# A change to a kernel

A Trainium2 kernel in raw Bass. Each change is traced through the code before it is run; then its result is given, and at the end why.

## The inputs

The reference program's inputs, by name, type and shape:

~~~text
L0_attn_x: float32 [16, 256, 128]
L0_attn_Wq: float32 [128, 128]
L0_attn_Wk: float32 [128, 128]
L0_attn_Wv: float32 [128, 128]
L0_attn_Wp: float32 [128, 128]
L0_attn_bp: float32 [128]
L0_attn_conv_w: float32 [128, 3]
L0_attn_conv_b: float32 [128]
L0_ffn_router_w: float32 [128, 8]
L0_ffn_router_b: float32 [8]
L0_ffn_gate_w: float32 [8, 128, 344]
L0_ffn_up_w: float32 [8, 128, 344]
L0_ffn_down_w: float32 [8, 344, 128]
L0_ffn_sh_gate_w: float32 [128, 344]
L0_ffn_sh_up_w: float32 [128, 344]
L0_ffn_sh_down_w: float32 [344, 128]
~~~

## The kernel

This version passes the check below. Parts that the changes do not touch are left out, as marked.

~~~python
from contextlib import ExitStack
import numpy as np
import concourse.bass as bass
from concourse import mybir
F32 = mybir.dt.float32
F32R = mybir.dt.float32r
I32 = mybir.dt.int32
ALU = mybir.AluOpType
# ... lines 9 to 14 stand in the diff
        self.n, self.k, self.r, self.least = n, k, r, least
    def past(self, depth):
        if isinstance(self.n, int):
            return self.n >= depth
        assert self.least >= depth
        return True
def pipeline(eng, total, lag, ring, step, between=None, loop=True, peeled=1):
    def at(s, r, k, least):
        def turn(d):
            if isinstance(s, int):
                n = s - d
                return Turn(n, n % ring, n // ring, n) if 0 <= n < total else None
            return Turn(s - d, (k - d) % ring, r + (k - d) // ring, least - d)
        return turn
    for s in range(peeled * ring if loop else total):
        step(at(s, 0, s % ring, s))
        if between and s == 0:
            between()
    if loop:
        with eng.Fori(peeled, total // ring) as r:
            for k in range(ring):
                step(at(r * ring + k, r, k, peeled * ring + k))
# ... lines 37 to 48 stand in the diff
    NT = B * S // P
    G = 4
    NG = NT // G
    GT = G * P
    BG = GT // S
    TB = S // P
    HEADS = 16
    HD = D // HEADS
    E, _, F = gate_w.shape
    FC = [P, P, F - 2 * P]
# ... lines 59 to 64 stand in the diff
    EPS = 1e-5
    assert D == P and len(FC) == 3 and 0 < FC[2] <= P and TILES % 8 == 0
    with ExitStack() as ctx:
        def sb(name, shape, dt=F32):
            return ctx.enter_context(nc.sbuf_tensor(name, shape, dt))
        def sem(name):
            return ctx.enter_context(nc.semaphore(name))
        acc = sb("acc", [P, NT, D])
        rec = sb("rec", [P, NT, REC])
        xT = sb("xT", [P, NT * P])
        W = sb("W", [P, E + 1, WCOLS], F32R)
        stage = sb("stage", [P, 2, GU + NC * P])
        split = sb("split", [P, 8192], F32R)
        work = sb("work", [P, 8392])
        ident = sb("ident", [P, P])
        head_rows = sb("head_rows", [P, HEADS])
        head_block = sb("head_block", [P, HEADS, HD])
        before = sb("before", [P, P])
# ... lines 83 to 86 left out
        router_sb = sb("router_sb", [P, E])
        rbias = sb("rbias", [P, E])
        bpb = sb("bpb", [P, D])
        cw = sb("cw", [P, 3])
        cb = sb("cb", [P, 1])
        pad = sb("pad", [P, REC])
# ... lines 93 to 98 stand in the diff
        tile_no = sb("tile_no", [P, TILES])
        mv = sb("mv", [P, NT, 2])
        small = sb("small", [P, 14, NT])
        cols = sb("cols", [P, 6, E])
# ... lines 103 to 109 stand in the diff
                n = int(np.prod(shape))
                v = base[:, at[0]:at[0] + n]
                at[0] += n
# ... lines 113 to 118 left out
        qT = take(2, GT)
# ... lines 120 to 129 left out
        L = take(NT, E)
        ex = take(NT, E)
        first = take(NT, E)
        second = take(NT, E)
        chosen = take(NT, E)
        L2 = take(NT, E)
        tmp = take(NT, E)
        upto = take(E, NT)
# ... lines 138 to 144 stand in the diff
        y_s = take(G, D)
        take = area(work)
        FP = NC * P
# ... lines 148 to 150 left out
        y_buf = take(4, D)
        xs = stage[:, :, :].rearrange("p a b -> p (a b)")[:, 0:8 * REC].rearrange("p (t w) -> p t w", w=REC)
        take = area(split)
        xh_s = take(2, GT)
        xl_s = take(2, GT)
# ... lines 156 to 158 left out
        xh_e = take(2, D)
# ... lines 160 to 165 left out
        def w_down(e):
            return W[:, e, 2 * GU:WCOLS].rearrange("p (c w) -> p c w", c=NC)
        PS = ctx.enter_context(nc.psum_tensor("PS", [P, 8, 512], F32))
        kv_psum = PS[:, 1:3, :].rearrange("p b (t w) -> p (b t) w", w=2 * D)
        consts_in = sem("consts_in")
        x_in = [sem(f"x_in{j}") for j in range(NG)]
        pool_const = sem("pool_const")
        masks_ready = sem("masks_ready")
        pad_ready = sem("pad_ready")
        slots_cleared = sem("slots_cleared")
# ... lines 176 to 181 stand in the diff
        xn_ready = sem("xn_ready")
# ... lines 183 to 192 stand in the diff
        counts_mm = sem("counts_mm")
        routed = sem("routed")
        tiles_ready = sem("tiles_ready")
        spread = sem("spread")
# ... lines 197 to 217 left out
        sh_xh = sem("sh_xh")
        sh_xl = sem("sh_xl")
        sh_gu_mm = sem("sh_gu_mm")
# ... lines 221 to 224 left out
        sh_y_mm = sem("sh_y_mm")
        sh_y_act = sem("sh_y_act")
        sh_step = sem("sh_step")
        sh_added = sem("sh_added")
        h_clear = sem("h_clear")
        xs_in = [sem(f"xs_in{j}") for j in range(2)]
        ex_xT_mm = sem("ex_xT_mm")
        ex_xh = sem("ex_xh")
        ex_xl = sem("ex_xl")
        ex_gu_mm = sem("ex_gu_mm")
# ... lines 235 to 241 left out
        meta_step = sem("meta_step")
        meta_ready = sem("meta_ready")
        ex_y = sem("ex_y")
        sends = sem("sends")
        sp_loads = sem("sp_loads")
        act_holds = sem("act_holds")
        y_sent = [sem(f"y_sent{j}") for j in range(4)]
        pair_in = [sem(f"pair_in{j}") for j in range(4)]
        fin_step = sem("fin_step")
        fin_ready = sem("fin_ready")
# ... lines 252 to 256 left out
        N_CONST = 8
        @block.sync
        def _(sp):
            for g in range(NG):
                sp.dma_start(acc[:, G * g:G * g + G, :], x_rows[:, G * g:G * g + G, :]).then_inc(x_in[g], 16)
            def load_weights(gate, up, down, k):
                sp.dma_start(stage[:, k, 0:F], gate).then_inc(stage_in[k], 16)
                sp.dma_start(stage[:, k, F:GU], up).then_inc(stage_in[k], 16)
                d = stage[:, k, GU:].rearrange("p (c w) -> p c w", c=NC)
                sp.dma_start(d[:, 0:2, :], down[0:2 * P, :].rearrange("(c p) w -> p c w", p=P)).then_inc(stage_in[k], 16)
                sp.dma_start(d[0:FC[2], 2, :], down[2 * P:F, :]).then_inc(stage_in[k], 16)
            sp.wait_ge(stage_clear, 1)
            load_weights(sh_gate_w, sh_up_w, sh_down_w, 0)
            load_weights(gate_w[0], up_w[0], down_w[0], 1)
            sp.wait_ge(pad_ready, 1)
            sp.dma_start(slot_rows, pad[:, :].unsqueeze(1).to_broadcast([P, TILES, REC])).then_inc(slots_cleared, 16)
            for e in range(1, E):
                sp.wait_ge(w_split, e)
                load_weights(gate_w[e], up_w[e], down_w[e], (e + 1) % 2)
            sp.wait_ge(w_split, E + 1)
            sp.wait_ge(spread, 16 * 2 * NT)
            def xs_load(turn):
                t = turn(0)
                if t.past(2):
                    sp.wait_ge(ex_xT_mm, 4 * t.n - 4)
                    sp.sem_inc(sp_loads, 1)
                    sp.wait_ge(meta_ready, t.n - 1)
                    sp.sem_inc(sp_loads, 1)
                sp.dma_start(xs[:, 4 * t.k:4 * t.k + 4, :],
                             slot_rows[:, bass.ds(t.n * 4, 4), :]).then_inc(xs_in[t.k], 16)
            pipeline(sp, TILES // 4, 0, 2, xs_load)
            for j in range(4):
                sp.wait_ge(y_sent[j], 16 * TILES // 4)
            pair = pair_out.rearrange("(t p) d -> p t d", p=P)
            Q = NT // 4
# ... lines 292 to 298 stand in the diff
                sp.dma_start(out_rows[:, j * Q:(j + 1) * Q, :], acc[:, j * Q:(j + 1) * Q, :]).then_inc(stored, 16)
            sp.wait_ge(stored, 64)
        @block.gpsimd
        def _(pool):
            c = Chain(pool, pool_const)
            pool.memset(stage[:, :, GU + 2 * P:], 0.0).then_inc(stage_clear, 1)
# ... lines 305 to 314 stand in the diff
                                      base=0, pattern=[[-HD, HEADS]], channel_multiplier=1))
            c.link(pool.affine_select(out=head_rows[:, :], in_=head_rows[:, :], compare_op=ALU.is_ge, fill=0.0,
                                      base=HD - 1, pattern=[[HD, HEADS]], channel_multiplier=-1))
            pool.tensor_copy(head_block[:, :, :], head_rows[:, :].unsqueeze(2).to_broadcast([P, HEADS, HD]))
            c.link(pool.memset(before[:, :], 1.0))
            c.link(pool.affine_select(out=before[:, :], in_=before[:, :], compare_op=ALU.is_gt, fill=0.0,
                                      base=0, pattern=[[1, P]], channel_multiplier=-1))
            c.link(pool.memset(same_expert[:, :, :], 1.0))
# ... lines 323 to 359 stand in the diff
            pe.wait_ge(consts_in, 16 * N_CONST)
            def norm_step(turn):
                if t := turn(0):
                    pe.wait_ge(xn_ready, t.n + 1)
# ... lines 364 to 384 stand in the diff
                nc.tensor.matmul(PS[:, 6, 0:NT * E], before[:, :], m, start=True, stop=True)
                nc.tensor.matmul(PS[:, 6, NT * E:2 * NT * E], ones[:, :], m, start=True, stop=True).then_inc(counts_mm, 1)
            def attention_step(turn):
# ... lines 388 to 426 left out
                if t := turn(2):
                    pe.wait_ge(at_ready, t.n + 1)
                    if t.past(1):
                        pe.wait_ge(proj_added, t.n)
                    for j in range(G):
                        m = nc.tensor.matmul(PS[:, 7, j * D:(j + 1) * D], atT[:, t.k, j * P:(j + 1) * P], wp_sb[:, :],
# ... lines 433 to 439 stand in the diff
                nc.tensor.matmul(out_ap, lh, rl, start=False, stop=False)
                return nc.tensor.matmul(out_ap, ll, rh, start=False, stop=True)
            def shared_step(turn):
                gu, y = turn(1), turn(2)
                for c in range(NC):
                    if gu:
                        par = (gu.k + c) % 2
                        if c == 0:
                            pe.wait_ge(sh_xl, gu.n + 1)
                        if gu.past(1) or c >= 2:
                            pe.wait_ge(sh_h, gu.n * NC + c - 1)
                        for which in range(2):
                            a = which * F + c * P
                            m = products(PS[0:FC[c], 2 * which + par, :],
# ... lines 454 to 463 stand in the diff
                        m.then_inc(sh_y_mm, 1)
            def down(out_ap, wd, hidden):
                for c in range(NC):
                    nc.tensor.matmul(out_ap, hidden(c, 0), wd[0:FC[c], c, :], start=(c == 0), stop=False)
                    m = nc.tensor.matmul(out_ap[:, 0:D], hidden(c, 1), wd[0:FC[c], c, 0:P],
                                         start=False, stop=(c == NC - 1))
# ... lines 470 to 475 stand in the diff
                    tile_expert[0:1, bass.ds(first, 4)], engines=(mybir.EngineType.PE,), min_val=0, max_val=E - 1,
                    skip_runtime_bounds_check_because="a count of seven comparisons")[1])
            known = {}
            def expert_step(turn):
                if t := turn(1):
                    if t.k == 7:
# ... lines 482 to 487 stand in the diff
                        pe.wait_ge(ex_h, t.n - 1)
                    p = t.k % 2
                    g, u = PS[:, p, 0:F], PS[:, 2 + p, 0:F]
                    nc.tensor.matmul(g, xh_e[:, p, :], w[:, 0:F], start=True, stop=False)
                    nc.tensor.matmul(g, xh_e[:, p, :], w[:, GU:GU + F], start=False, stop=False)
                    nc.tensor.matmul(u, xh_e[:, p, :], w[:, F:GU], start=True, stop=False)
# ... lines 494 to 505 stand in the diff
                        pe.wait_ge(ex_hl, t.n - 1)
                    p = t.k % 2
                    for c in range(NC):
                        m = nc.tensor.transpose(PS[:, 4 + p, c * P:(c + 1) * P], h_e[:, p, c * P:(c + 1) * P], ident[:, :])
                    m.then_inc(ex_hT_mm, 1)
                if t := turn(3):
                    wd = W[:, bass.ds(known[t.k], 1), 2 * GU:WCOLS].rearrange("p e (c w) -> p (e c) w", c=NC)
                    pe.wait_ge(ex_hl, t.n + 1)
                    if t.past(1):
                        pe.wait_ge(ex_y, t.n)
# ... lines 516 to 520 left out
        def _(act):
            for dst, src in ((wq_sb, wqT), (wkv_sb, wkvT), (wp_sb, wpT), (cw, conv_w), (router_sb, router_w)):
                act.dma_start(dst[:, :], src).then_inc(consts_in, 16)
# ... lines 524 to 543 stand in the diff
                    if t.past(2):
                        act.wait_ge(num_mm, t.n - 1)
                    nc.scalar.activation(qT[:, t.k, :], PS[:, 0, :], ACT.Relu, scale=-1.0).then_inc(act_step, 1)
                    act.wait_ge(act_step, 2 * t.n + 1)
                    nc.scalar.activation(qT[:, t.k, :], qT[:, t.k, :], ACT.Exp, scale=-1.0).then_inc(q_act, 1)
# ... lines 549 to 553 left out
                    nc.scalar.copy(vb[:, t.k * G:(t.k + 1) * G, 0:D], kv_psum[:, :, D:2 * D]).then_inc(v_act, 1)
                    act.wait_ge(act_step, 2 * t.n + 2)
                    nc.scalar.activation(kk, kk, ACT.Exp, scale=-1.0).then_inc(k_act, 1)
                if t := turn(0):
                    act.dma_start(xr[:, t.k, :], xT[:, bass.ds(t.n * GT, GT)]).then_inc(xr_in[t.k], 16)
                if t := turn(1):
                    if t.past(2):
                        act.wait_ge(at_ready, t.n - 1)
                        act.sem_inc(act_holds, 1)
                    nc.scalar.activation(loc[:, t.k, :], xT[:, bass.ds(t.n * GT, GT)], ACT.Identity,
                                         bias=cb[:, 0:1], scale=cw[:, 1:2]).then_inc(loc_act, 1)
# ... lines 565 to 578 stand in the diff
                        act.wait_ge(sh_gu_mm, m + 1)
# ... lines 580 to 612 stand in the diff
                    if t.past(2):
                        act.wait_ge(ex_y_mm, t.n - 1)
                    nc.scalar.copy(hh_e[:, p, :], PS[:, 4 + p, 0:FP]).then_inc(ex_hh, 1)
                if t := turn(3):
                    p = t.k % 2
                    act.wait_ge(ex_y_mm, t.n + 1)
                    act.wait_ge(meta_ready, 2 * t.r + t.k // 4 + 1)
                    if t.past(2):
                        act.wait_ge(ex_y, t.n - 1)
                    nc.scalar.activation(y_half[:, p, :], PS[:, 7, P:2 * P], ACT.Copy,
                                         scale=wslot[:, t.k:t.k + 1]).then_inc(ex_y_act, 1)
            pipeline(act, TILES, 3, 8, expert_step)
        @block.vector
        def _(dve):
# ... lines 627 to 636 left out
            veps, std, r, t1, t2, rstd = (small[:, i, :] for i in range(6))
            c.link(V.tensor_scalar(veps, mv[:, :, 1], EPS, None, ALU.add))
            assert c.n == NORM_VAR
            dve.wait_ge(std_ready, 1)
            c.link(V.reciprocal(r, std))
            c.link(V.tensor_tensor(t1, r, r, ALU.mult))
# ... lines 643 to 660 stand in the diff
            c.link(V.tensor_tensor(L, PS[:, 4, 0:NT * E].rearrange("p (t e) -> p t e", e=E), by_expert(rbias[:, :]), ALU.add))
            c.link(V.tensor_reduce(m1, L, AX.X, ALU.max))
# ... lines 663 to 684 stand in the diff
            c.link(V.tensor_tensor(w2, p2, t2, ALU.mult))
            c.link(V.tensor_tensor(t1, i1, i2, ALU.is_lt))
# ... lines 687 to 696 stand in the diff
            c.link(V.tensor_tensor_scan(upto.rearrange(flat), same_expert[:, :, :].rearrange(flat),
                                        totals.rearrange(flat), 0.0, ALU.mult, ALU.add))
            n_tiles, ends, base = cols[:, 0, :], cols[:, 1, :], cols[:, 2, :]
# ... lines 700 to 708 left out
            c.link(V.tensor_tensor(pos, PS[:, 6, 0:NT * E].rearrange("p (t e) -> p t e", e=E),
                                   upto.rearrange("p e t -> p t e"), ALU.add))
            c.link(V.tensor_tensor(pos, pos, chosen, ALU.mult))
# ... lines 712 to 727 stand in the diff
            def attention_step(turn):
                if t := turn(1):
                    dve.wait_ge(loc_act, t.n + 1)
                    l3 = loc[:, t.k, :].rearrange(seq, s=S)
                    x3 = xT[:, bass.ds(t.n * GT, GT)].rearrange(seq, s=S)
                    V.scalar_tensor_tensor(l3[:, :, 1:S], x3[:, :, 0:S - 1], cw[:, 0:1], l3[:, :, 1:S],
                                           ALU.mult, ALU.add).then_inc(conv_step, 1)
                    dve.wait_ge(conv_step, t.n + 1)
                    V.scalar_tensor_tensor(l3[:, :, 0:S - 1], x3[:, :, 1:S], cw[:, 2:3], l3[:, :, 0:S - 1],
                                           ALU.mult, ALU.add).then_inc(loc_ready, 1)
                if t := turn(0):
                    dve.wait_ge(q_act, t.n + 1)
                    V.scalar_tensor_tensor(qT[:, t.k, :], PS[:, 0, :], 0.0, qT[:, t.k, :],
                                           ALU.max, ALU.add).then_inc(q_ready, 1)
                if t := turn(1):
# ... lines 743 to 749 left out
                    V.tensor_tensor(km[:, :, D:D + HEADS], st[:, :, D:D + 1].to_broadcast([P, BG, HEADS]),
                                    head_rows[:, :].unsqueeze(1).to_broadcast([P, BG, HEADS]), ALU.mult).then_inc(kvm_ready, 1)
                if t := turn(2):
# ... lines 753 to 756 left out
                    V.tensor_tensor(atT[:, t.k, :], PS[:, 6, :], loc[:, t.k, :], ALU.add).then_inc(at_ready, 1)
                if t := turn(0):
                    dve.wait_ge(k_act, t.n + 1)
                    kk = kb[:, t.k * G:(t.k + 1) * G, :]
                    V.scalar_tensor_tensor(kk, kv_psum[:, :, 0:D], 0.0, kk, ALU.max, ALU.add).then_inc(k_ready, 1)
                if t := turn(1):
# ... lines 763 to 767 left out
                    V.reciprocal(rden, den).then_inc(num_step, 1)
# ... lines 769 to 777 left out
                if t := turn(2):
                    dve.wait_ge(proj_mm, t.n + 1)
# ... lines 780 to 791 stand in the diff
                        dve.wait_ge(sh_silu, m + 1)
# ... lines 793 to 832 stand in the diff
                    p = t.k % 2
                    V.tensor_tensor(xl_e[:, p, :], PS[:, 6, 0:P], xh_e[:, p, :].bitcast(F32),
                                    ALU.subtract).then_inc(ex_xl, 1)
                if t := turn(1):
# ... lines 837 to 840 left out
                    V.tensor_tensor(h_e[:, p, 0:F], PS[:, 2 + p, 0:F], silu_e[:, p, :], ALU.mult).then_inc(ex_h, 1)
                if t := turn(2):
                    p = t.k % 2
                    dve.wait_ge(ex_hh, t.n + 1)
                    V.tensor_tensor(hl_e[:, p, :], PS[:, 4 + p, 0:FP], hh_e[:, p, :].bitcast(F32),
# ... lines 846 to 853 stand in the diff
                    V.scalar_tensor_tensor(y_buf[:, t.k % 4, :], PS[:, 7, 0:P],
                                           wslot[:, t.k:t.k + 1], y_half[:, p, :], ALU.mult, ALU.add).then_inc(ex_y, 1)
            pipeline(dve, TILES, 3, 8, expert_step)
            Q = NT // 4
            for j in range(4):
                dve.wait_ge(pair_in[j], 32)
                a = acc[:, j * Q:(j + 1) * Q, :]
# ... lines 861 to 867 stand in the diff
def kernel(**inputs):
    import concourse.bacc as bacc
# ... lines 870 to 872 left out
    def dram(name, a):
        a = np.ascontiguousarray(a)
        arrays[name] = a
        return nc.dram_tensor(name, a.shape, mybir.dt.from_np(a.dtype), kind="ExternalInput").ap()
# ... lines 877 to 884 left out
    slots = nc.dram_tensor("slots", (n_slots, d + 4), F32, kind="Internal").ap()
    pair_out = nc.dram_tensor("pair_out", (2 * tokens + n_slots, d), F32, kind="Internal").ap()
# ... lines 887 to 889 left out
~~~

## The check

Each version is built for the chip and then run in the instruction-level simulator with its race detector on. The run must end, and the outputs must be finite and agree with the reference within bounds. A version can fail by a data race, a semaphore race, a deadlock, NaN or inf, wrong values, a read of memory that it has not written, or a refusal by the build. The simulator fills memory that was never written with NaN and refuses most reads of bytes that still belong to an earlier tile.

## Change 1, to the kernel above

~~~diff
--- before.py
+++ after.py
@@ -9,6 +9,7 @@
 ACT = mybir.ActivationFunctionType
 AX = mybir.AxisListType
 P = 128
+BY_ACT = [0, 1, 4, 5]
 NORM_VAR = 3
 class Turn:
     def __init__(self, n, k, r, least):
@@ -37,12 +38,14 @@
     for s in range(total, total + lag):
         step(at(s, 0, s % ring, s))
 class Chain:
-    def __init__(self, eng, sem, start=0):
-        self.eng, self.sem, self.n = eng, sem, start
+    def __init__(self, eng, sem, start=0, hold=None):
+        self.eng, self.sem, self.n, self.hold = eng, sem, start, hold
     def link(self, ins):
         self.n = self.n + 1
         ins.then_inc(self.sem, 1)
         self.eng.wait_ge(self.sem, self.n)
+        if self.hold is not None:
+            self.eng.sem_inc(self.hold, 1)
 def build(nc, x, wqT, wkvT, wpT, bp, conv_w, conv_b, router_w, router_b,
           gate_w, up_w, down_w, sh_gate_w, sh_up_w, sh_down_w, out, slots, pair_out):
     B, S, D = x.shape
@@ -59,6 +62,7 @@
     NC = len(FC)
     TILES = NT * 2 + E
     REC = D + 4
+    LOW, ROW, HIGH = slice(0, 2 + D), slice(2, 2 + D), slice(2, REC)
     GU = 2 * F
     WCOLS = 2 * GU + NC * 2 * P
     TOK = NT * P
@@ -93,6 +97,8 @@
         slot_id = sb("slot_id", [P, TILES])
         same_expert = sb("same_expert", [P, E, NT])
         expert_id = sb("expert_id", [P, E])
+        expert_id_up = sb("expert_id_up", [P, E])
+        tile_ends = sb("tile_ends", [P, 2, TILES])
         tile_expert = sb("tile_expert", [P, TILES], I32)
         slot_lo = sb("slot_lo", [P, NT], I32)
         slot_hi = sb("slot_hi", [P, NT], I32)
@@ -103,7 +109,7 @@
         counts_i = sb("counts_i", [P, 2, E], I32)
         dest = sb("dest", [P, 8], I32)
         wslot = sb("wslot", [P, 8])
-        meta = sb("meta", [P, 6, 4])
+        meta = sb("meta", [P, 4, 4])
         def area(base):
             at = [0]
             def take(*shape):
@@ -138,7 +144,6 @@
         pos = first
         totals = second.rearrange("p t e -> p (t e)").rearrange("p (e t) -> p e t", e=E)
         stats = work[:, routing_at:routing_at + NT * 6].rearrange("p (t s) -> p t s", s=6)
-        lgT = qT[0:E, :, :]
         take = area(work)
         silu_s = take(2, GT)
         h_s = take(2, GT)
@@ -176,6 +181,7 @@
         stage_in = [sem(f"stage_in{j}") for j in range(2)]
         stage_clear = sem("stage_clear")
         w_high = sem("w_high")
+        w_high_act = sem("w_high_act")
         w_split = sem("w_split")
         ln_step = sem("ln_step")
         std_ready = sem("std_ready")
@@ -183,10 +189,9 @@
         bias_added = sem("bias_added")
         xT_mm = sem("xT_mm")
         xT_out = sem("xT_out")
-        lg_mm = sem("lg_mm")
-        lg_out = sem("lg_out")
         logits_mm = sem("logits_mm")
         rt_step = sem("rt_step")
+        tile_step = sem("tile_step")
         shifted = sem("shifted")
         exp_ready = sem("exp_ready")
         chosen_ready = sem("chosen_ready")
@@ -292,7 +297,7 @@
             for j in range(4):
                 sp.dma_start(xT[:, j * Q * P:(j + 1) * Q * P].rearrange("p (t d) -> p t d", d=D),
                              pair[:, j * Q:(j + 1) * Q, :]).then_inc(pair_in[j], 16)
-                sp.dma_start(rec[:, j * Q:(j + 1) * Q, 0:D],
+                sp.dma_start(rec[:, j * Q:(j + 1) * Q, ROW],
                              pair[:, NT + j * Q:NT + (j + 1) * Q, :]).then_inc(pair_in[j], 16)
             for j in range(4):
                 sp.wait_ge(fin_ready, j + 1)
@@ -305,10 +310,11 @@
             c.link(pool.memset(ident[:, :], 0.0))
             c.link(pool.affine_select(out=ident[:, :], in_=ident[:, :], compare_op=ALU.not_equal, fill=1.0,
                                       base=0, pattern=[[-1, P]], channel_multiplier=1))
-            c.link(pool.memset(pad[:, 0:D], 0.0))
-            c.link(pool.memset(pad[:, D:D + 1], float(2 * TOK)))
-            c.link(pool.memset(pad[:, D + 1:D + 2], -1.0))
-            pool.memset(pad[:, D + 2:REC], 0.0).then_inc(pad_ready, 1)
+            c.link(pool.memset(pad[:, ROW], 0.0))
+            for i in (0, REC - 2):
+                c.link(pool.memset(pad[:, i:i + 1], float(TOK)))
+                c.link(pool.memset(pad[:, i + 1:i + 2], 0.0))
+            pool.sem_inc(pad_ready, 1)
             pool.memset(ones[:, :], 1.0)
             c.link(pool.memset(head_rows[:, :], 1.0))
             c.link(pool.affine_select(out=head_rows[:, :], in_=head_rows[:, :], compare_op=ALU.is_ge, fill=0.0,
@@ -323,37 +329,60 @@
             pool.memset(same_expert[:, :, 0:1], 0.0)
             exact = {"allow_small_or_imprecise_dtypes": True}
             pool.iota(expert_id[:, :], [[1, E]], base=0, channel_multiplier=0, **exact)
+            pool.iota(expert_id_up[:, :], [[1, E]], base=E, channel_multiplier=0, **exact)
             pool.iota(tile_no[:, :], [[1, TILES]], base=0, channel_multiplier=0, **exact)
             pool.iota(slot_id[:, :], [[P, TILES]], base=0, channel_multiplier=1, **exact)
             pool.memset(vb[:, :, D:D + 1], 1.0)
-            pool.iota(rec[:, :, D], [[P, NT]], base=0, channel_multiplier=1, **exact).then_inc(masks_ready, 1)
+            pool.iota(rec[:, :, 0], [[P, NT]], base=-TOK, channel_multiplier=1, **exact)
+            pool.iota(rec[:, :, REC - 2], [[P, NT]], base=0, channel_multiplier=1, **exact).then_inc(masks_ready, 1)
+            by_pool = 0
             for n in range(E + 1):
+                if n == 4:
+                    pool.wait_ge(consts_in, 16 * N_CONST)
+                    pool.wait_ge(xn_ready, NG)
+                    pool.tensor_tensor(acc[:, :, :], acc[:, :, :], bpb[:, :].unsqueeze(1).to_broadcast([P, NT, D]),
+                                       ALU.add).then_inc(bias_added, 1)
                 k, e = n % 2, (n - 1) % (E + 1)
                 pool.wait_ge(stage_in[k], 64 * (n // 2 + 1))
                 d, d_in = w_down(e), stage[:, k, GU:].rearrange("p (c w) -> p c w", c=NC)
-                pool.tensor_copy(W[:, e, 0:GU], stage[:, k, 0:GU])
-                pool.tensor_copy(d[:, :, 0:P], d_in).then_inc(w_high, 1)
-                pool.wait_ge(w_high, n + 1)
+                if n in BY_ACT:
+                    pool.wait_ge(w_high_act, BY_ACT.index(n) + 1)
+                else:
+                    pool.tensor_copy(W[:, e, 0:GU], stage[:, k, 0:GU])
+                    pool.tensor_copy(d[:, :, 0:P], d_in).then_inc(w_high, 1)
+                    by_pool += 1
+                    pool.wait_ge(w_high, by_pool)
                 pool.tensor_tensor(W[:, e, GU:2 * GU], stage[:, k, 0:GU], W[:, e, 0:GU].bitcast(F32), ALU.subtract)
                 pool.tensor_tensor(d[:, :, P:2 * P], d_in, d[:, :, 0:P].bitcast(F32), ALU.subtract).then_inc(w_split, 1)
-            pool.wait_ge(consts_in, 16 * N_CONST)
-            pool.wait_ge(xn_ready, NG)
-            pool.tensor_tensor(acc[:, :, :], acc[:, :, :], bpb[:, :].unsqueeze(1).to_broadcast([P, NT, D]),
-                               ALU.add).then_inc(bias_added, 1)
             pool.wait_ge(routed, 1)
             pool.wait_ge(slots_cleared, 16)
             for t in range(NT):
-                for at in (slot_lo, slot_hi):
-                    pool.indirect_dma_start(out=slots, out_offset=bass.IndirectOffsetOnAxis(ap=at[:, t:t + 1], axis=0),
-                                            in_=rec[:, t, :], in_offset=None).then_inc(spread, 16)
+                for at, part in ((slot_lo, LOW), (slot_hi, HIGH)):
+                    pool.indirect_dma_start(out=slots.rearrange("n (a b) -> (n a) b", b=2), out_offset=bass.IndirectOffsetOnAxis(ap=at[:, t:t + 1], axis=0),
+                                            in_=rec[:, t, part], in_offset=None).then_inc(spread, 16)
             def send(turn):
-                t = turn(0)
-                pool.wait_ge(ex_y, t.n + 1)
-                pool.sem_inc(sends, 1)
-                pool.indirect_dma_start(out=pair_out,
-                                        out_offset=bass.IndirectOffsetOnAxis(ap=dest[:, t.k:t.k + 1], axis=0),
-                                        in_=y_buf[:, t.k % 4, :], in_offset=None).then_inc(y_sent[t.k % 4], 16)
-            pipeline(pool, TILES, 0, 8, send)
+                if t := turn(0):
+                    pool.wait_ge(xs_in[t.k], 16 * (t.r + 1))
+                    c = Chain(pool, meta_step, t.n * 4, hold=sends)
+                    four = slice(4 * t.k, 4 * t.k + 4)
+                    m4 = xs[:, four, :]
+                    place, none = meta[:, 2 * t.k, :], meta[:, 2 * t.k + 1, :]
+                    pool.tensor_tensor(wslot[:, four], m4[:, :, 1], m4[:, :, REC - 1], ALU.add)
+                    c.link(pool.tensor_tensor(place, m4[:, :, 0], m4[:, :, REC - 2], ALU.add))
+                    c.link(pool.tensor_single_scalar(none, place, float(2 * TOK), ALU.is_ge))
+                    c.link(pool.tensor_tensor(none, none, slot_id[:, bass.ds(t.n * 4, 4)], ALU.mult))
+                    c.link(pool.tensor_tensor(place, place, none, ALU.add))
+                    pool.tensor_copy(dest[:, four], place).then_inc(meta_ready, 1)
+                if t := turn(1):
+                    pool.wait_ge(meta_ready, t.n + 1)
+                    for j in range(4):
+                        pool.wait_ge(ex_y, 4 * t.n + j + 1)
+                        pool.sem_inc(sends, 1)
+                        k = 4 * t.k + j
+                        pool.indirect_dma_start(out=pair_out,
+                                                out_offset=bass.IndirectOffsetOnAxis(ap=dest[:, k:k + 1], axis=0),
+                                                in_=y_buf[:, j, :], in_offset=None).then_inc(y_sent[j], 16)
+            pipeline(pool, TILES // 4, 1, 2, send)
         @block.tensor
         def _(pe):
             pe.wait_ge(masks_ready, 1)
@@ -364,21 +393,15 @@
                     if t.past(2):
                         pe.wait_ge(xT_out, t.n - 1)
                     for j in range(G):
-                        m = nc.tensor.transpose(PS[:, t.k, j * P:(j + 1) * P], rec[:, t.n * G + j, 0:D], ident[:, :])
+                        m = nc.tensor.transpose(PS[:, t.k, j * P:(j + 1) * P], rec[:, t.n * G + j, ROW], ident[:, :])
                     m.then_inc(xT_mm, 1)
                 if t := turn(1):
                     pe.wait_ge(xT_out, t.n + 1)
-                    if t.past(2):
-                        pe.wait_ge(lg_out, t.n - 1)
-                    nc.tensor.matmul(PS[0:E, 2 + t.k, :], router_sb[:, :], xT[:, bass.ds(t.n * GT, GT)],
-                                     start=True, stop=True).then_inc(lg_mm, 1)
-                if t := turn(2):
-                    pe.wait_ge(lg_out, t.n + 1)
-                    for j in range(G):
-                        m = nc.tensor.matmul(PS[:, 4, bass.ds((t.n * G + j) * E, E)], lgT[:, t.k, j * P:(j + 1) * P],
-                                             ident[0:E, 0:E], start=True, stop=True)
+                    for j in range(t.n * G, t.n * G + G):
+                        m = nc.tensor.matmul(PS[:, 4, j * E:(j + 1) * E], xT[:, j * P:(j + 1) * P], router_sb[:, :],
+                                             start=True, stop=True)
                     m.then_inc(logits_mm, 1)
-            pipeline(pe, NG, 2, 2, norm_step, loop=False)
+            pipeline(pe, NG, 1, 2, norm_step, loop=False)
             def count_tokens():
                 pe.wait_ge(chosen_ready, 1)
                 m = chosen.rearrange("p t e -> p (t e)")
@@ -433,7 +456,7 @@
                                              start=True, stop=True)
                     m.then_inc(proj_mm, 1)
             pipeline(pe, NG, 2, 2, attention_step, between=count_tokens, peeled=2)
-            pe.wait_ge(w_split, E + 1)
+            pe.wait_ge(w_split, 1)
             def products(out_ap, left, right):
                 (lh, ll), (rh, rl) = left, right
                 nc.tensor.matmul(out_ap, lh, rh, start=True, stop=False)
@@ -454,10 +477,10 @@
                                          (W[:, E, a:a + FC[c]], W[:, E, GU + a:GU + a + FC[c]]),
                                          (xh_s[:, gu.k, :], xl_s[:, gu.k, :]))
                         m.then_inc(sh_gu_mm, 1)
-                    if c == 1 and y:
+                    if c == NC - 1 and y:
                         pe.wait_ge(sh_hl, y.n * NC + NC)
-                        if y.past(1):
-                            pe.wait_ge(sh_added, y.n)
+                        if y.past(2):
+                            pe.wait_ge(sh_added, y.n - 1)
                         for j in range(G):
                             m = down(PS[:, 4 + 2 * y.k + j // 2, (j % 2) * 2 * P:(j % 2 + 1) * 2 * P], w_down(E),
                                      lambda c, h, j=j: (hh_s, hl_s)[h][0:FC[c], y.k * NC + c, j * P:(j + 1) * P])
@@ -470,6 +493,7 @@
                 return m
             pipeline(pe, NG, 2, 2, shared_step, peeled=2)
             pe.wait_ge(tiles_ready, 1)
+            pe.wait_ge(w_split, E + 1)
             pe.wait_ge(h_clear, 1)
             def experts_of(first):
                 return list(nc.values_load_multi_w_load_instructions(
@@ -482,6 +506,13 @@
                         known.update(enumerate(experts_of(t.n - 3), 4))
                     if t.k % 4 == 0:
                         known.update(enumerate(experts_of(t.n), t.k))
+                if t := turn(0):
+                    pe.wait_ge(xs_in[t.k // 4], 16 * (t.r + 1))
+                    if t.past(1):
+                        pe.wait_ge(ex_xl, t.n)
+                    nc.tensor.transpose(PS[:, 6, 0:P], xs[:, t.k, 0:D],
+                                        ident[:, :]).then_inc(ex_xT_mm, 1)
+                if t := turn(1):
                     w = W[:, bass.ds(known[t.k], 1), 0:2 * GU].rearrange("p e w -> p (e w)")
                     pe.wait_ge(ex_xl, t.n + 1)
                     if t.past(2):
@@ -494,12 +525,6 @@
                     nc.tensor.matmul(u, xh_e[:, p, :], w[:, GU + F:2 * GU], start=False, stop=False)
                     nc.tensor.matmul(g, xl_e[:, p, :], w[:, 0:F], start=False, stop=True)
                     nc.tensor.matmul(u, xl_e[:, p, :], w[:, F:GU], start=False, stop=True).then_inc(ex_gu_mm, 1)
-                if t := turn(0):
-                    pe.wait_ge(xs_in[t.k // 4], 16 * (t.r + 1))
-                    if t.past(1):
-                        pe.wait_ge(ex_xl, t.n)
-                    nc.tensor.transpose(PS[:, 6, 0:P], xs[:, t.k, 0:D],
-                                        ident[:, :]).then_inc(ex_xT_mm, 1)
                 if t := turn(2):
                     pe.wait_ge(ex_h, t.n + 1)
                     if t.past(2):
@@ -524,20 +549,26 @@
             act.dma_start(cb[:, :], conv_b.unsqueeze(1)).then_inc(consts_in, 16)
             act.dma_start(rbias[:, :], router_b.partition_broadcast(P)).then_inc(consts_in, 16)
             act.dma_start(bpb[:, :], bp.partition_broadcast(P)).then_inc(consts_in, 16)
+            def high_parts(turns):
+                for n in turns:
+                    act.wait_ge(stage_in[n % 2], 64 * (n // 2 + 1))
+                    e = (n - 1) % (E + 1)
+                    nc.scalar.copy(W[:, e, 0:GU], stage[:, n % 2, 0:GU])
+                    nc.scalar.copy(w_down(e)[:, :, 0:P],
+                                   stage[:, n % 2, GU:].rearrange("p (c w) -> p c w", c=NC)).then_inc(w_high_act, 1)
+            high_parts(BY_ACT[:2])
             act.wait_ge(ln_step, NORM_VAR)
             nc.scalar.activation(small[:, 1, :], small[:, 0, :], ACT.Sqrt).then_inc(std_ready, 1)
             def norm_step(turn):
                 if t := turn(0):
                     act.wait_ge(xT_mm, t.n + 1)
                     nc.scalar.copy(xT[:, bass.ds(t.n * GT, GT)], PS[:, t.k, :]).then_inc(xT_out, 1)
-                if t := turn(1):
-                    act.wait_ge(lg_mm, t.n + 1)
-                    if t.past(2):
-                        act.wait_ge(logits_mm, t.n - 1)
-                    nc.scalar.copy(lgT[:, t.k, :], PS[0:E, 2 + t.k, :]).then_inc(lg_out, 1)
-            pipeline(act, NG, 1, 2, norm_step, peeled=2)
+            pipeline(act, NG, 0, 2, norm_step)
+            high_parts(BY_ACT[2:])
             act.wait_ge(shifted, 1)
             nc.scalar.activation(ex, ex, ACT.Exp).then_inc(exp_ready, 1)
+            act.wait_ge(shifted, 2)
+            nc.scalar.activation(small[:, 5, :], small[:, 5, :], ACT.Exp).then_inc(exp_ready, 1)
             def attention_step(turn):
                 if t := turn(1):
                     act.wait_ge(q_mm, t.n + 1)
@@ -565,14 +596,14 @@
             act.wait_ge(xT_out, NG)
             pipeline(act, NG, 1, 2, attention_step, peeled=2)
             act.wait_ge(proj_mm, NG)
-            act.wait_ge(w_split, E + 1)
             y_psum = [PS[:, 4 + 2 * k:6 + 2 * k, :].rearrange("p b (t w) -> p (b t) w", w=2 * P) for k in range(2)]
             def shared_step(turn):
-                if t := turn(0):
-                    if t.past(2):
-                        act.wait_ge(sh_gu_mm, NC * (t.n - 1))
-                    nc.scalar.copy(xh_s[:, t.k, :], xT[:, bass.ds(t.n * GT, GT)]).then_inc(sh_xh, 1)
-                gu, y = turn(1), turn(2)
+                if t := turn(3):
+                    act.wait_ge(sh_y_mm, t.n + 1)
+                    if t.past(1):
+                        act.wait_ge(sh_added, t.n)
+                    nc.scalar.copy(y_s, y_psum[t.k][:, :, P:2 * P]).then_inc(sh_y_act, 1)
+                gu, before_gu = turn(1), turn(2)
                 for c in range(NC):
                     if gu:
                         par, m = (gu.k + c) % 2, gu.n * NC + c
@@ -580,33 +611,31 @@
                         if gu.past(1) or c >= 2:
                             act.wait_ge(sh_h, m - 1)
                         nc.scalar.activation(silu_s[0:FC[c], par, :], PS[0:FC[c], par, :], ACT.Silu).then_inc(sh_silu, 1)
-                    high = (gu, c - 1) if c else (y, NC - 1)
-                    if high[0]:
-                        t, c1 = high
+                    t, c1 = (gu, c - 1) if c else (before_gu, NC - 1)
+                    if t:
                         act.wait_ge(sh_h, t.n * NC + c1 + 1)
                         if t.past(2):
                             act.wait_ge(sh_y_mm, t.n - 1)
                         nc.scalar.copy(hh_s[0:FC[c1], t.k * NC + c1, :], h_s[0:FC[c1], (t.k + c1) % 2, :]).then_inc(sh_hh, 1)
-                    if c == 1 and y:
-                        act.wait_ge(sh_y_mm, y.n + 1)
-                        if y.past(1):
-                            act.wait_ge(sh_added, y.n)
-                        nc.scalar.copy(y_s, y_psum[y.k][:, :, P:2 * P]).then_inc(sh_y_act, 1)
-            pipeline(act, NG, 2, 2, shared_step, peeled=3)
+                    if c == 0 and (t := turn(0)):
+                        if t.past(2):
+                            act.wait_ge(sh_gu_mm, NC * (t.n - 1))
+                        nc.scalar.copy(xh_s[:, t.k, :], xT[:, bass.ds(t.n * GT, GT)]).then_inc(sh_xh, 1)
+            pipeline(act, NG, 3, 2, shared_step, peeled=2)
             act.wait_ge(sh_added, NG)
             def expert_step(turn):
+                if t := turn(0):
+                    act.wait_ge(ex_xT_mm, t.n + 1)
+                    if t.past(2):
+                        act.wait_ge(ex_gu_mm, t.n - 1)
+                    p = t.k % 2
+                    nc.scalar.copy(xh_e[:, p, :], PS[:, 6, 0:P]).then_inc(ex_xh, 1)
                 if t := turn(1):
                     p = t.k % 2
                     act.wait_ge(ex_gu_mm, t.n + 1)
                     if t.past(2):
                         act.wait_ge(ex_h, t.n - 1)
                     nc.scalar.activation(silu_e[:, p, :], PS[:, p, 0:F], ACT.Silu).then_inc(ex_silu, 1)
-                if t := turn(0):
-                    act.wait_ge(ex_xT_mm, t.n + 1)
-                    if t.past(2):
-                        act.wait_ge(ex_gu_mm, t.n - 1)
-                    p = t.k % 2
-                    nc.scalar.copy(xh_e[:, p, :], PS[:, 6, 0:P]).then_inc(ex_xh, 1)
                 if t := turn(2):
                     p = t.k % 2
                     act.wait_ge(ex_hT_mm, t.n + 1)
@@ -643,18 +672,17 @@
             c.link(V.tensor_tensor(t2, t1, veps, ALU.mult))
             c.link(V.tensor_scalar(t1, t2, -0.5, 1.5, ALU.mult, ALU.add))
             c.link(V.tensor_tensor(rstd, r, t1, ALU.mult))
-            with dve.Fori(0, NG) as g:
-                for j in range(G):
-                    t = g * G + j
-                    m = V.tensor_scalar(rec[:, bass.ds(t, 1), 0:D], acc[:, bass.ds(t, 1), :],
-                                        mv[:, bass.ds(t, 1), 0], rstd[:, bass.ds(t, 1)], ALU.subtract, ALU.mult)
-                m.then_inc(xn_ready, 1)
+            for t in range(NT):
+                m = V.tensor_scalar(rec[:, t, ROW], acc[:, t, :], mv[:, t, 0:1], rstd[:, t:t + 1],
+                                    ALU.subtract, ALU.mult)
+                if t % G == G - 1:
+                    m.then_inc(xn_ready, 1)
             c = Chain(dve, rt_step)
             def by_token(v):
                 return v.unsqueeze(2).to_broadcast([P, NT, E])
             def by_expert(v):
                 return v.unsqueeze(1).to_broadcast([P, NT, E])
-            (m1, i1, m2, i2, ssum, rsum, p1, p2, t1, t2, w1, w2, hi, lo) = (small[:, i, :] for i in range(14))
+            (m1, i1, m2, i2, ssum, e2, p1, p2, t1, t2, w1, w2, hi, lo) = (small[:, i, :] for i in range(14))
             dve.wait_ge(masks_ready, 1)
             dve.wait_ge(consts_in, 16 * N_CONST)
             dve.wait_ge(logits_mm, NG)
@@ -663,22 +691,19 @@
             V.tensor_tensor(ex, L, by_token(m1), ALU.subtract).then_inc(shifted, 1)
             def largest(values, m, i, mask):
                 c.link(V.tensor_tensor(tmp, values, by_token(m), ALU.is_equal))
-                c.link(V.tensor_scalar(tmp, tmp, -float(E), float(E), ALU.mult, ALU.add))
-                c.link(V.tensor_tensor(tmp, tmp, by_expert(expert_id[:, :]), ALU.add))
+                c.link(V.scalar_tensor_tensor(tmp, tmp, -float(E), by_expert(expert_id_up[:, :]), ALU.mult, ALU.add))
                 c.link(V.tensor_reduce(i, tmp, AX.X, ALU.min))
                 c.link(V.tensor_tensor(mask, by_expert(expert_id[:, :]), by_token(i), ALU.is_equal))
             largest(L, m1, i1, first)
             c.link(V.scalar_tensor_tensor(L2, first, -3.0e38, L, ALU.mult, ALU.add))
             c.link(V.tensor_reduce(m2, L2, AX.X, ALU.max))
+            V.tensor_tensor(e2, m2, m1, ALU.subtract).then_inc(shifted, 1)
             largest(L2, m2, i2, second)
             V.tensor_tensor(chosen, first, second, ALU.add).then_inc(chosen_ready, 1)
-            dve.wait_ge(exp_ready, 1)
+            dve.wait_ge(exp_ready, 2)
             c.link(V.tensor_reduce(ssum, ex, AX.X, ALU.add))
-            c.link(V.reciprocal(rsum, ssum))
-            c.link(V.tensor_tensor(ex, ex, by_token(rsum), ALU.mult))
-            for mask, p in ((first, p1), (second, p2)):
-                c.link(V.tensor_tensor(tmp, ex, mask, ALU.mult))
-                c.link(V.tensor_reduce(p, tmp, AX.X, ALU.add))
+            c.link(V.reciprocal(p1, ssum))
+            c.link(V.tensor_tensor(p2, e2, p1, ALU.mult))
             c.link(V.scalar_tensor_tensor(t1, p1, 1e-20, p2, ALU.add, ALU.add))
             c.link(V.reciprocal(t2, t1))
             c.link(V.tensor_tensor(w1, p1, t2, ALU.mult))
@@ -687,10 +712,10 @@
             c.link(V.tensor_tensor(t2, i1, i2, ALU.is_gt))
             c.link(V.tensor_tensor(p1, w1, t1, ALU.mult))
             c.link(V.tensor_tensor(p2, w2, t2, ALU.mult))
-            c.link(V.tensor_tensor(rec[:, :, D + 2], p1, p2, ALU.add))
+            c.link(V.tensor_tensor(rec[:, :, 1], p1, p2, ALU.add))
             c.link(V.tensor_tensor(p1, w1, t2, ALU.mult))
             c.link(V.tensor_tensor(p2, w2, t1, ALU.mult))
-            c.link(V.tensor_tensor(rec[:, :, D + 3], p1, p2, ALU.add))
+            c.link(V.tensor_tensor(rec[:, :, REC - 1], p1, p2, ALU.add))
             dve.wait_ge(counts_mm, 1)
             c.link(V.tensor_copy(totals, PS[:, 6, NT * E:2 * NT * E].rearrange("p (t e) -> p e t", e=E)))
             flat = "p e t -> p (e t)"
@@ -712,16 +737,9 @@
             c.link(V.tensor_reduce(hi, pos, AX.X, ALU.max))
             c.link(V.tensor_reduce(lo, pos, AX.X, ALU.add))
             c.link(V.tensor_tensor(lo, lo, hi, ALU.subtract))
-            V.tensor_copy(rec[:, :, D + 1], hi)
-            V.tensor_copy(slot_hi[:, :], hi)
-            V.tensor_copy(slot_lo[:, :], lo).then_inc(routed, 1)
-            at, nxt = L2.rearrange("p t e -> p (t e)")[:, 0:TILES], L.rearrange("p t e -> p (t e)")[:, 0:TILES]
-            c.link(V.tensor_scalar(at, tile_no[:, :], ends[:, 0:1], None, ALU.is_ge))
-            for e in range(1, E - 1):
-                c.link(V.scalar_tensor_tensor(nxt, tile_no[:, :], ends[:, e:e + 1], at, ALU.is_ge, ALU.add))
-                at, nxt = nxt, at
-            V.tensor_copy(tile_expert[:, :], at).then_inc(tiles_ready, 1)
-            dve.wait_ge(tiles_ready, 1)
+            V.tensor_scalar(slot_hi[:, :], hi, float(REC // 2), 1.0, ALU.mult, ALU.add)
+            V.tensor_scalar(slot_lo[:, :], lo, float(REC // 2), None, ALU.mult).then_inc(routed, 1)
+            dve.wait_ge(routed, 1)
             dve.wait_ge(bias_added, 1)
             num_psum = [PS[:, 4 + b, 0:2 * (D + HEADS)].rearrange("p (t w) -> p t w", t=2) for b in range(2)]
             seq = "p (b s) -> p b s"
@@ -780,12 +798,22 @@
                     a = acc[:, bass.ds(t.n * G, G), :].rearrange("p t d -> p (t d)")
                     V.tensor_tensor(a, PS[:, 7, :], a, ALU.add).then_inc(proj_added, 1)
             pipeline(dve, NG, 2, 2, attention_step, peeled=2)
+            c = Chain(dve, tile_step)
+            at, nxt = tile_ends[:, 0, :], tile_ends[:, 1, :]
+            c.link(V.tensor_scalar(at, tile_no[:, :], ends[:, 0:1], None, ALU.is_ge))
+            for e in range(1, E - 1):
+                c.link(V.scalar_tensor_tensor(nxt, tile_no[:, :], ends[:, e:e + 1], at, ALU.is_ge, ALU.add))
+                at, nxt = nxt, at
+            V.tensor_copy(tile_expert[:, :], at).then_inc(tiles_ready, 1)
             def shared_step(turn):
-                gu, y = turn(1), turn(2)
-                if t := turn(0):
-                    dve.wait_ge(sh_xh, t.n + 1)
-                    V.tensor_tensor(xl_s[:, t.k, :], xT[:, bass.ds(t.n * GT, GT)], xh_s[:, t.k, :].bitcast(F32),
-                                    ALU.subtract).then_inc(sh_xl, 1)
+                if t := turn(3):
+                    dve.wait_ge(sh_y_act, t.n + 1)
+                    a = acc[:, bass.ds(t.n * G, G), :]
+                    V.tensor_tensor(a, PS[:, 4 + 2 * t.k:6 + 2 * t.k, :].rearrange("p b (t w) -> p (b t) w", w=2 * P)[:, :, 0:P],
+                                    a, ALU.add).then_inc(sh_step, 1)
+                    dve.wait_ge(sh_step, t.n + 1)
+                    V.tensor_tensor(a, a, y_s, ALU.add).then_inc(sh_added, 1)
+                gu, before_gu = turn(1), turn(2)
                 for c in range(NC):
                     if gu:
                         par, m, f = (gu.k + c) % 2, gu.n * NC + c, FC[c]
@@ -793,40 +821,18 @@
                         if gu.past(1) or c >= 2:
                             dve.wait_ge(sh_hl, m - 1)
                         V.tensor_tensor(h_s[0:f, par, :], PS[0:f, 2 + par, :], silu_s[0:f, par, :], ALU.mult).then_inc(sh_h, 1)
-                    low = (gu, c - 1) if c else (y, NC - 1)
-                    if low[0]:
-                        t, c1 = low
+                    t, c1 = (gu, c - 1) if c else (before_gu, NC - 1)
+                    if t:
                         dve.wait_ge(sh_hh, t.n * NC + c1 + 1)
                         V.tensor_tensor(hl_s[0:FC[c1], t.k * NC + c1, :], h_s[0:FC[c1], (t.k + c1) % 2, :],
                                         hh_s[0:FC[c1], t.k * NC + c1, :].bitcast(F32), ALU.subtract).then_inc(sh_hl, 1)
-                    if c == 1 and y:
-                        dve.wait_ge(sh_y_act, y.n + 1)
-                        a = acc[:, bass.ds(y.n * G, G), :]
-                        V.tensor_tensor(a, PS[:, 4 + 2 * y.k:6 + 2 * y.k, :].rearrange("p b (t w) -> p (b t) w", w=2 * P)[:, :, 0:P],
-                                        a, ALU.add).then_inc(sh_step, 1)
-                        dve.wait_ge(sh_step, y.n + 1)
-                        V.tensor_tensor(a, a, y_s, ALU.add).then_inc(sh_added, 1)
-            pipeline(dve, NG, 2, 2, shared_step, peeled=2)
+                    if c == 0 and (t := turn(0)):
+                        dve.wait_ge(sh_xh, t.n + 1)
+                        V.tensor_tensor(xl_s[:, t.k, :], xT[:, bass.ds(t.n * GT, GT)], xh_s[:, t.k, :].bitcast(F32),
+                                        ALU.subtract).then_inc(sh_xl, 1)
+            pipeline(dve, NG, 3, 2, shared_step, peeled=2)
             dve.wait_ge(sh_added, NG)
             V.memset(h_e[:, :, F:FP], 0.0).then_inc(h_clear, 1)
-            LINKS = 8
-            def slot_data(t):
-                dve.wait_ge(xs_in[t.k // 4], 16 * (t.r + 1))
-                n0 = (2 * t.r + t.k // 4) * LINKS
-                c = Chain(dve, meta_step, n0)
-                is_hi, not_hi, a, b, is_pad, d = (meta[:, i, :] for i in range(6))
-                m4 = xs[:, t.k:t.k + 4, :]
-                token, high, wl, wh = (m4[:, :, D + i] for i in range(4))
-                ids = slot_id[:, bass.ds(t.n, 4)]
-                c.link(V.tensor_tensor(is_hi, high, ids, ALU.is_equal))
-                c.link(V.tensor_tensor(not_hi, high, ids, ALU.not_equal))
-                c.link(V.tensor_tensor(a, is_hi, wh, ALU.mult))
-                c.link(V.tensor_tensor(b, not_hi, wl, ALU.mult))
-                c.link(V.tensor_tensor(wslot[:, t.k:t.k + 4], a, b, ALU.add))
-                c.link(V.scalar_tensor_tensor(d, is_hi, float(TOK), token, ALU.mult, ALU.add))
-                c.link(V.tensor_scalar(is_pad, high, 0.0, None, ALU.is_lt))
-                c.link(V.tensor_tensor(is_pad, is_pad, ids, ALU.mult))
-                V.tensor_tensor(dest[:, t.k:t.k + 4], d, is_pad, ALU.add).then_inc(meta_ready, 1)
             def expert_step(turn):
                 if t := turn(0):
                     dve.wait_ge(ex_xh, t.n + 1)
@@ -846,8 +852,6 @@
                                     ALU.subtract).then_inc(ex_hl, 1)
                 if t := turn(3):
                     p = t.k % 2
-                    if t.k % 4 == 0:
-                        slot_data(t)
                     dve.wait_ge(ex_y_act, t.n + 1)
                     if t.past(4):
                         dve.wait_ge(y_sent[t.k % 4], 16 * (2 * t.r + t.k // 4))
@@ -861,7 +865,7 @@
                 V.tensor_tensor(a, a, xT[:, j * Q * P:(j + 1) * Q * P].rearrange("p (t d) -> p t d", d=D),
                                 ALU.add).then_inc(fin_step, 1)
                 dve.wait_ge(fin_step, j + 1)
-                V.tensor_tensor(a, a, rec[:, j * Q:(j + 1) * Q, 0:D], ALU.add).then_inc(fin_ready, 1)
+                V.tensor_tensor(a, a, rec[:, j * Q:(j + 1) * Q, ROW], ALU.add).then_inc(fin_ready, 1)
 _SHAPES = [("L0_attn_bp", None), ("L0_attn_conv_w", None), ("L0_attn_conv_b", None), ("L0_ffn_router_w", None),
            ("L0_ffn_router_b", None), ("L0_ffn_gate_w", None), ("L0_ffn_up_w", None), ("L0_ffn_down_w", None),
            ("L0_ffn_sh_gate_w", None), ("L0_ffn_sh_up_w", None), ("L0_ffn_sh_down_w", None)]
~~~

### Trace

1. Hunks in order.
- `BY_ACT`, `Chain.hold`, and `LOW, ROW, HIGH` = 0:130, 2:130, 2:132. New `expert_id_up`, `tile_ends`; `meta` is [P,4,4]; `lgT` goes.
- Semaphores: `w_high_act` and `tile_step` in, `lg_mm` and `lg_out` out.
- SP loads pair rows into `rec[..., ROW]`.
- Pool: `pad` layout, iotas into `rec` columns 0 and 130, weight split shared with ScalarE, bias add moved to n == 4, scatter in pairs, slot metadata moved to Pool.
- PE: direct logits into bank 4, shared `down` at c == 2, expert transpose before gate/up.
- ACT: `high_parts`, second Exp, reordered shared and expert steps.
- DVE: unrolled norm, short top-2 weights, scaled slot indices, tile search after attention, reordered shared step, `slot_data` removed.

2. Weight split. n = 0,1,4,5 go to ScalarE, giving e = E,0,3,4. Pool waits `w_high_act` for 1,2,3,4 at those n, and `w_high` for 1,2 at n = 2,3. Could `stage` be reloaded under ScalarE? The load for n waits `w_split` n-1, which counts turn n-2; Pool's increment for n-2 follows its wait on ScalarE. Could n == 4 deadlock? Pool waits `xn_ready` NG, which needs ScalarE's Sqrt. ScalarE reaches that after n = 0,1, whose loads need only `stage_clear`. The load for n = 4 needs `w_split` 3, for n = 5 `w_split` 4, both before the bias add. No cycle.

3. Norm and logits. `matmul(PS[:, 4, j*E:...], xT[:, j*P:...], router_sb)` contracts over D and gives [128 tokens, E]. PE waits `xT_out` t.n+1, and DVE waits `logits_mm` NG before reading bank 4. Each result is one matmul, so a later start flag in the bank clears bits but no data, as the Trainium skill page on PSUM states. `for t in range(NT)` increments `xn_ready` at t = 3, 7, and so on, NG in all.

4. Top-2. `tmp*(-E) + (id+E)` gives id where equal and id+E elsewhere, the old value. p1 = 1/ssum, and p2 = exp(m2-m1)/ssum. Does `e2` in small slot 5 overwrite `rstd` early? It is written after `logits_mm` NG, downstream of every norm. `shifted` 1 then 2 and `exp_ready` 2 order the two Exps. The weights stand.

5. Slot record. Token row: column 0 = token-TOK, column 1 = low weight, 2:130 = the normalised row, 130 = token, 131 = high weight. Pairs per slot: 132/2 = 66. LOW starts at pair 66*lo and covers elements 0 to 129. HIGH starts at 66*hi+1 and covers 2 to 131, ending inside the slot. Padding keeps (TOK,0) at the other end. `place` = column 0 + column 130: low gives token, high TOK+token, padding 2*TOK. The weight sum matches too. Every column of `pad` is written before `pad_ready`.

6. Metadata on Pool. Four links at start `t.n*4` agree with the count. The last unlinked copy increments `meta_ready`. Is `wslot` overwritten early? Pool's step n follows the send of group n-2, which waited `ex_y` 4n-4, so both readers are done. Is `dest` overwritten while the scatters of group n-2 are pending? No `y_sent` wait covers that group. The four completed Pool links lie between descriptor generation and the overwrite. Whether the detector holds the index read until DMA completion is not shown, so this stays a small risk.
Deadlock: `xs_in` for group n needs transposes through tile 4n-5. DVE then needs `y_sent` only through tile 4n-13, already sent.

7. Shared step. At PE step s, `y` = s-2 at c == 2 needs `sh_hl` 3y+3, made by DVE at c = 0 of the same step after h of (y+1, 0), whose products PE issued first. Banks 4+2k are reused after `sh_added` y.n-1, two turns back. ScalarE and DVE use turn(3) with lag 3 and peeled 2, so least is 1 and `past(1)` holds. `xh_s` waits `sh_gu_mm` 3(n-1). At the end s = NG+1 supplies the last `hl` and s = NG+2 the last add. PE's first wait `w_split` 1 is exactly the shared expert (e = E), and all nine-style turns `E + 1` are awaited before the routed experts.

8. Tile search. `ends` lives in `cols`, `at` and `nxt` in `tile_ends`, both separate allocations. Links order each pass, and `tiles_ready` precedes PE's loads of `tile_expert`. It closes.

9. Expert order. PE at step n transposes tile n after `ex_xl` n, then runs gate/up of tile n-1. ScalarE's copy of tile n waits `ex_gu_mm` n-1, from PE's preceding step. Bank 6 is free once `ex_xl` n shows both readers done. Synchronisation holds.

10. Who reads the moved row? The norm transpose reads `rec[..., ROW]`, the final add reads `ROW`, the pair load writes `ROW`. The expert transpose, re-added in this diff, is `nc.tensor.transpose(PS[:, 6, 0:P], xs[:, t.k, 0:D], ident[:, :])`. Is `xs` shifted to compensate? Its view is `stage` 0:8*REC with w=REC, starting at element 0, and Pool reads `m4[:, :, 0]` and `m4[:, :, REC - 1]` from it as identifiers and weights. `xs_load` copies whole slot rows with the `pad` width. So 0:D is elements 0 to 127.

11. Concrete effect. For a low-slot token, PE receives token-TOK as feature 0, the low weight as feature 1, and row features 0 to 125 as features 2 to 127; features 126 and 127 are lost. A high-slot record gives TOK, 0, then the shifted row. `w_down` and the gate/up weights in `W` are loaded unshifted from their inputs, so nothing realigns them. Gate and up are dominated by an identifier of hundreds or thousands times weight row 0. All these bytes are written and finite, so no NaN or unwritten read comes with it.

12. Forecast. The misaligned transpose acts on every routed tile and schedule, while the `dest` reuse in step 6 is only a possible objection. The run should end with finite outputs whose expert contribution is wrong well beyond the bounds.

Verdict before the run: it gives wrong values (chance of passing: 4 in 100).

### Result

The version failed with a data race.

~~~text
RaceCondition: Single-core race (core 0)
WRITE(dest) without proper synchronization with prior op READ(dest) that updates y_sent0 to 16, but this WRITE only waited on y_sent0 >= 0.
Prior Instruction I-490 :  PL DMACopy out=[dt.float32@pair_out_set:[[128, 17408], [1, 128]]] in=[dt.float32@work_set+1712:[[8392, 128], [1, 128]], dt.int32@dest_set:[[8, 128], [1, 1]], R[Pool_last_index_488]] queue=qPoolDynamic mode=Copy oob_is_err=True cce_op=AluOpType.bypass single_packet=False ant_dge_precooked=False  update:S[y_sent0]+=16
Current Instruction I-545 :  PL TensorCopy out=[dt.int32@dest_set:[[8, 128], [1, 4]]] in=[dt.float32@meta_set:[[16, 128], [1, 4]]]  update:S[meta_ready]++1
~~~

## Trying a fix

Step 6 found it: I-545, `dest` copy of group 2, reuses columns that I-490, a group 0 scatter, still reads; only `y_sent0` reaching 16 proves that ended. All four `y_sent` need `16 * (t.n - 1)`. Steps 10 and 11 also hold: the expert transpose must read `ROW`.

~~~diff
--- before.py
+++ after.py
@@ -373,4 +373,8 @@
                     c.link(pool.tensor_tensor(none, none, slot_id[:, bass.ds(t.n * 4, 4)], ALU.mult))
                     c.link(pool.tensor_tensor(place, place, none, ALU.add))
+                    if t.past(2):
+                        for j in range(4):
+                            pool.wait_ge(y_sent[j], 16 * (t.n - 1))
+                            pool.sem_inc(sends, 1)
                     pool.tensor_copy(dest[:, four], place).then_inc(meta_ready, 1)
                 if t := turn(1):
@@ -511,5 +515,5 @@
                     if t.past(1):
                         pe.wait_ge(ex_xl, t.n)
-                    nc.tensor.transpose(PS[:, 6, 0:P], xs[:, t.k, 0:D],
+                    nc.tensor.transpose(PS[:, 6, 0:P], xs[:, t.k, ROW],
                                         ident[:, :]).then_inc(ex_xT_mm, 1)
                 if t := turn(1):
~~~

Before group n overwrites `dest`, groups 0 to n-2 have issued n-1 scatters on each `y_sent`, so each wait covers exactly the pending readers. Those scatters are already issued, so no cycle forms, and later increments follow the waits. `ROW` is 128 wide and restores the features. The added `sends` increments follow the existing pattern. The remaining risk is a race in another reordered step, hidden by this one. Chance of passing: 77 in 100.

The patched version passed the check.

The run confirms that both edits together pass; the patched version was not run on a chip. The `y_sent` waits cure the reported race with no more order than the reuse of `dest` needs. They give up an overlap: Pool cannot finish group n's metadata while group n-2's scatters are pending. The sends of group n-1 come after that, so the first of them now waits for all four scatters of group n-2; before, the send of tile j in the group waited, through `ex_y`, only for scatters 0 to j of group n-2. The `ROW` edit was not tested alone, so that hunk is argued from the code only.

## Why change 1 failed

A scatter's read of its index column counts as pending until a wait or an explicit drain of Pool proves its completion; the message shows it pending here, with `y_sent0` not known to have reached 16. `ex_y` at 4n-4 shows, through DVE's own waits, only the sends of group n-3, while `dest` has eight columns, so group n reuses those of group n-2. Before the change DVE wrote `dest` after waiting `y_sent` for all four tiles of group n-1, which covered group n-2.

On a chip the harm is unclear: the Trainium skill's DMA page says that Q7 cores build the descriptors of this queue, and four completed links separate issue from overwrite.

The trace in hindsight. Step 6 reached the place, and its "No `y_sent` wait covers that group" was right. It then let "The four completed Pool links lie between descriptor generation and the overwrite" shrink this to "a small risk". The links count `meta_step`; none is the scatter's completion, whose only increment is `.then_inc(y_sent[j], 16)`. The order is missing on every schedule, so step 12 was wrong to call the reuse "only a possible objection".

The removed DVE `slot_data` would have shown it: DVE reached it for group n after `dve.wait_ge(y_sent[t.k % 4], 16 * (2 * t.r + t.k // 4))` for the four tiles of group n-1, each 16(n-1). Moving the write to Pool lost that.

Step 6's "4n-13" recounts as 4n-14; no deadlock follows. Steps 10 and 11 name a second fault, `xs[:, t.k, 0:D]`, which the code bears out and the patched version mends with `ROW`.

To carry over. When a write of a DMA's index column moves to another engine, recount which completion waits that new engine holds, directly or through others, for the last scatter using that column. Completed compute links on the issuing queue do not count as the scatter's completion for this check.
